# A change to a kernel

A Trainium2 kernel in raw Bass. Each change is traced through the code before it is run; then its result is given, and at the end why.

## The inputs

From the reference program:

~~~python
kernel_name = 'mk_adaln_d2_jaxref_r8_20d611'
~~~

The reference program's inputs, by name, type and shape:

~~~text
L0_attn_x: float32 [8, 256, 256]
L0_attn_Wq: float32 [256, 256]
L0_attn_Wk: float32 [256, 64]
L0_attn_Wv: float32 [256, 64]
L0_attn_Wo: float32 [256, 256]
L0_ffn_W1: float32 [1024, 256]
L0_ffn_W2: float32 [256, 1024]
L0_ffn_W3: float32 [1024, 256]
L0_c: float32 [8, 256]
L0_wmod: float32 [256, 1536]
L1_attn_Wq: float32 [256, 2048]
L1_attn_bq: float32 [2048]
L1_attn_Wk: float32 [256, 128]
L1_attn_bk: float32 [128]
L1_attn_Wv: float32 [256, 128]
L1_attn_bv: float32 [128]
L1_attn_Wo: float32 [2048, 256]
L1_attn_bo: float32 [256]
L1_ffn_gate_w: float32 [16, 256]
L1_ffn_w13: float32 [16, 352, 256]
L1_ffn_w2: float32 [16, 256, 176]
L1_ffn_sw13: float32 [704, 256]
L1_ffn_sw2: float32 [256, 352]
L1_c: float32 [8, 256]
L1_wmod: float32 [256, 1536]
~~~

## The kernel

This version passes the check below. Parts that the changes do not touch are left out, as marked.

~~~python
from contextlib import ExitStack
import concourse.bass as bass
from concourse import mybir
import numpy as np
F32 = mybir.dt.float32
F32R = mybir.dt.float32r
BF16 = mybir.dt.bfloat16
I32 = mybir.dt.int32
ALU = mybir.AluOpType
ACT = mybir.ActivationFunctionType
AX = mybir.AxisListType
P = 128
NB = 8
# ... lines 14 to 22 left out
EXP = 16
# ... lines 24 to 107 left out
def wait(eng, sem, b, per, n):
    v = b * per + n
    if isinstance(v, int) and v <= 0:
        return
    eng.wait_ge(sem, v)
# ... lines 113 to 120 left out
    def __call__(self, eng, ins, hold=True):
# ... lines 122 to 143 left out
def adaln_two_layers(nc, x, consts, routeb, routef, padrows, cT, wmod, wq, wk, wv, wo, w13, w2, wk1, wv1, bcol1, wo1,
                     bo1, gate, moe, gate_rows, xs, acc, out):
    ctx = ExitStack()
    with ctx:
        def sb(name, shape, dt=F32):
            return ctx.enter_context(nc.sbuf_tensor(name, shape, dt))
        def sem(name):
            return ctx.enter_context(nc.semaphore(name))
        XA = sb("residual", [P, NB * TT, D])
        IDT = sb("ident", [P, P])
        def aliased(name, shape, dt=F32):
            with nc.sbuf_tensor(name, shape, dt) as t:
# ... lines 156 to 181 left out
        CNT = sb("r_counts", [P, NB + 1, EXP], BF16)
# ... lines 183 to 189 left out
        with nc.sbuf_tensor("tile_onehot", [P, NT, EXP], BF16) as OH, nc.sbuf_tensor("tile_y", [P, 4, D], F32) as YS, \
                nc.sbuf_tensor("tile_index", [P, NT], I32) as IX:
# ... lines 192 to 200 left out
        TRI1 = sb("rank_rows", [P, 2 * P], BF16)
# ... lines 202 to 230 left out
        def s0(name, shape, dt=F32):
            return layer0.enter_context(nc.sbuf_tensor(name, shape, dt))
# ... lines 233 to 248 left out
        WO = s0("wo", [P, KC, D])
# ... lines 250 to 269 left out
        with nc.sbuf_tensor("route_tables", [P, F_ALL - F_ROW], F32) as RFL, \
                nc.sbuf_tensor("tile_compare", [P, EXP, EXP], F32) as CMP, nc.sbuf_tensor("tile_weight", [P, NT], F32) as CC:
            pass
        L1B = sb("attn1", [P, 3, T])
        KT1, VT1, OT1 = L1B[:, 0, :], L1B[:, 1, :], L1B[:, 0, :]
        V1 = L1B[:, 2, :].rearrange("p (i d) -> p i d", i=TT)
        PT1 = HTT[0]
        P1 = XN[0]
        SM = sb("softmax1", [P, 8])
        NM1, NMB1, DEN1, RDN1 = SM[:, 0:2], SM[:, 2:4], SM[:, 4:6], SM[:, 6:8]
        HR = sb("token_rows", [P, 2, TT, ROW])
        XT = HR[:, :, :, :].rearrange("p a t c -> p (a t) c")
        PS = ctx.enter_context(nc.psum_tensor("psum", [P, 8, 512], F32))
        SPA = PS[:, 0:2, :].rearrange("p b n -> p (b n)")
        SPB = PS[:, 2, :]
        ring = [PS[:, i, :] for i in range(4)]
        OP = PS[:, 4, :]
        GUP = [PS[:, 5, :], PS[:, 6, :]]
        FO = PS[:, 7, :]
        CTX = [OP, ring[3]]
        B_MOD = [(ring[0], ring[1], ring[2]), (GUP[0], GUP[1], FO)]
        B_MODT = [ring[3], GUP[0]]
        B_Q, B_K, B_V = (ring[0], OP), GUP[0], ring[3]
        B_KST, B_QST = ring[1], (ring[3], ring[0], ring[3], ring[3])
        B_MAX = (ring[1], ring[0], ring[2], OP)
        B_NMT = ring[3]
        B_OT = (ring[1], ring[2], ring[3], OP)
        B_XNT, B_CTXT, B_WO = ring[0], ring[1], ring[2]
        BK = [PS[:, i, :] for i in range(8)]
        B_H2, B_RT = BK[3], BK[4]
        RANK = B_RT[:, 2 * EXP:4 * EXP]
        COUNT = B_RT[:, 4 * EXP:5 * EXP]
        ld_mod1, ld_selqk = sem("ld_mod1"), sem("ld_sel_qk")
        (ld_x, ld_consts, ld_w0, ld_w13, ld_w2, ld_mod, ld_wo1, ld_rest, ld_early) = (
            sem(n) for n in ("ld_x", "ld_constants", "ld_attn0", "ld_w13", "ld_w2raw", "ld_mod", "ld_wo1raw",
                             "ld_rest", "ld_moe_early"))
        LOTS = RAWS[1:5]
        ld_late = [sem(f"ld_moe_late{i}") for i in range(len(LOTS))]
        ld_shared, ld_last, ld_route, rows_ready = (sem(n) for n in (
            "ld_moe_shared", "ld_moe_last", "ld_route", "rows_ready"))
        ld_tile = [sem(f"ld_tile{i}") for i in range(4)]
        ld_acc = [sem(f"ld_acc{i}") for i in range(NB // 2)]
        sh_stored = [sem(f"shared_stored{i}") for i in range(2)]
        sent = [sem(f"rows_sent{i}") for i in range(2)]
        added = [sem(f"added{i}") for i in range(2)]
        gates_stored, out_stored = sem("gates_stored"), sem("out_stored")
        dve_setup, pool_setup, act_setup = sem("dve_setup"), sem("pool_setup"), sem("act_setup")
        (cs_ready, mod_ps, mod_sb, modT_ps, modc_ready, gr_ready, w2_ps, w2_ping, w2_done, w2_split, w13_split,
         wo1_done, wo1_ps, consts_ready, late_high, early_done) = (sem(n) for n in (
            "cond_ready", "mod_in_psum", "mod_in_sbuf", "modT_in_psum", "mod_cols_ready", "gate_rows_ready",
            "w2_in_psum", "w2_evacuated", "w2_ready", "w2_split", "w13_split", "wo1_ready", "wo1_in_psum", "consts_ready",
            "late_high", "early_done"))
        late_low = sem("late_low")
        def names(which):
            some = ("gate_in", "mv", "rstd", "xn", "xnT", "hT", "x_done") + (("hT_split",) if which == "f" else ())
            return {n: sem(f"{n}_{which}") for n in some}
        L = dict(attn=names("a"), ffn=names("f"))
        def nth(layer, b):
            return b if layer == 0 else NB + b
        G0 = NB * HT
        s = {n: sem(n) for n in (
            "q_ps", "k_ps", "v_ps", "rope_done", "qk_rot", "qk_high", "qk_split", "v_done", "kst_ps", "kst_done", "qst_ps",
            "qst_act", "s_ps", "max_done", "nm_split", "nmT_ps", "nmT_done",
            "st_ps", "exp_done", "masked", "pv_ps", "o_done", "oT_ps", "ctx_done", "ctxT_ps", "ctxT_done",
            "wo_ps", "wo_read",
            "gu_ps", "tanh", "hid", "high", "low", "down_used", "ffn0_read",
            "act1", "hidT_ps", "y1_done",
            "xT_ps", "x_high", "x_low", "weighted", "tab_ready", "onehot",
            "kv1_ps", "kv1_done", "v1T_ps", "v1_done", "s1_ps", "nmb1", "exp1", "p1_norm", "pT1_ps", "pT1_done",
            "o1_ps", "o1_done", "wo1_ps", "wo1_read",
            "lg_ps", "lmax", "lexp", "row_ps", "row_done", "row_set", "selected", "rank_ps", "placed", "count_ps",
            "tail_dve", "tail_pool")}
        ch = {k: sem("steps_" + k) for k in ("dve_a0", "dve_f0", "dve_b", "pool_t", "dve_na", "dve_nf", "pool_a", "pool_f")}
        rows_in = [sem(f"rows_in{c}") for c in range(2)]
        mod_cols_in = [sem(f"mod_cols_in_{w}") for w in "af"]
        turns = {e: sem("turns_" + e) for e in ("dve", "pe", "pool")}
        def xtile(b, tt):
            if isinstance(b, int):
                return XA[:, b * TT + tt, :]
            return XA[:, bass.ds(b * TT + tt, 1), :].rearrange("p a d -> p (a d)")
        def xboth(b):
            return XA[:, b * TT:(b + 1) * TT, :] if isinstance(b, int) else XA[:, bass.ds(b * TT, TT), :]
        def layer0_turns(eng, turn):
            turn(0, None, 1)
            turn(1, 0, 2)
            with eng.Fori(2, NB - 1) as i:
                turn(i, i - 1, i + 1)
            turn(NB - 1, NB - 2, None)
        def before(jf):
            return None if jf is None or (isinstance(jf, int) and jf == 0) else jf - 1
        PE0_MAX = {0: [("gu", 1)], 1: [("gu", 2)], 2: [("down", 0), ("gu", 3)], 3: [("down", 1)], 4: [("gu", 4)]}
        PE0_CTX = {0: [("down", 2)], 1: [("gu", 5)], 2: [("down", 3)], 3: [("down", 4)], 4: [("gu", 6)]}
        DVE0 = {0: 0, 1: 1, 2: 2, 3: 3}
        DVE0_CTX = {0: 5, 3: 6}
        ACT0_CTX = {1: [("high", 4), ("tanh", 5)], 2: [("high", 5)], 4: [("tanh", 6)], 5: [("high", 6)]}
        POOL0_CTX = {1: 4, 3: 5, 6: 6}
        STEPS_PE = {2: "xnT", 4: "kv", 6: "scores", 10: "probsT", 12: "ctx", 14: "wo"}
        STEPS_ACT = {3: "modulate", 5: "kv", 7: "v", 8: "exp", 11: "probsT", 13: "ctx"}
        STEPS_DVE = {0: "mean", 1: "norm", 7: "max", 9: "softmax", 15: "wo", 16: "mean2", 18: "mean_next"}
        STEPS_POOL = {0: "rstd", 16: "rstd2", 18: "rstd_next"}
        SLOTS = [(n // 8, n % 8) for n in range(8, 11 + 2 * NSH + 1)]
        def shared_at(t, k, after):
            n = 8 * t + k - 11 - after
            return n // 2 if n >= 0 and n % 2 == 0 and n // 2 < NSH else None
        def late_at(t, k):
            n = EARLY + 3 * (t - 1) + {0: 0, 4: 1, 6: 2}.get(k, 99)
            return n if n < 2 * 13 else None
        LAST_AT = [8, 10, 12, 14, 16, 18]
        LAST_USED = 32
        POOL_TAIL = [2, 5]
        DVE_TAIL = [b for b in range(NB) if b not in POOL_TAIL]
        block = ctx.enter_context(nc.Block())
        @block.sync
        def _(sp):
            sp.dma_start(CT[:, :, :, :], cT).then_inc(ld_x, 16)
            sp.dma_start(XA[:, 0:TT, :], x[0:T, :].rearrange("(n p) d -> p n d", p=P)).then_inc(ld_x, 16)
            sp.dma_start(WMOD[:, 0, :, :], wmod[:, 0, :, :]).then_inc(ld_mod, 16)
            sp.dma_start(CON[:, :], consts[:, 0:C_ALL]).then_inc(ld_consts, 16)
            sp.dma_start(IDT[:, :], consts[:, C_ID:C_ID + P]).then_inc(ld_consts, 16)
            sp.dma_start(W2RAW, w2).then_inc(ld_w2, 16)
            sp.dma_start(WK[:, :, :, :], wk).then_inc(ld_w0, 16)
            sp.dma_start(WV[:, :, :], wv).then_inc(ld_w0, 16)
            sp.dma_start(WQ[:, :, :, :], wq).then_inc(ld_w0, 16)
            sp.dma_start(SELQK, consts[:, S_Q:S_ALL]).then_inc(ld_selqk, 16)
            sp.dma_start(WMOD[:, 1, :, :], wmod[:, 1, :, :]).then_inc(ld_mod1, 16)
            sp.dma_start(W13RAW[:, :, :, :], w13).then_inc(ld_w13, 16)
            sp.dma_start(WO[:, :, :], wo).then_inc(ld_rest, 16)
            sp.dma_start(XA[:, TT:NB * TT, :], x[T:NB * T, :].rearrange("(n p) d -> p n d", p=P)).then_inc(ld_rest, 16)
            sp.dma_start(WK1[:, :, :], wk1).then_inc(ld_rest, 16)
            sp.dma_start(WV1[:, :, :], wv1).then_inc(ld_rest, 16)
            sp.dma_start(BC1[:, :], bcol1).then_inc(ld_rest, 16)
            sp.dma_start(BO1[:, :], spread(bo1.rearrange("(a d) -> a d", a=1), 0, P)).then_inc(ld_rest, 16)
            sp.dma_start(GW[:, :, :], gate).then_inc(ld_rest, 16)
            sp.dma_start(TRI1[:, :], routeb.bitcast(BF16)).then_inc(ld_route, 16)
            sp.dma_start(RF[:, :], routef[:, 0:F_ROW]).then_inc(ld_route, 16)
            def store_gates(l):
                sp.wait_ge(gr_ready, l + 1)
                sp.dma_start(gate_rows[l], GR[:, :, :]).then_inc(gates_stored, 16)
# ... lines 408 to 492 left out
        def _(po):
# ... lines 494 to 572 left out
            def send(b, k0, k1):
                par = b % 2
                po.wait_ge(s["placed"], b + 1)
                po.wait_ge(s["row_done"], b + 1)
                po.wait_ge(s["row_set"], b + 1)
# ... lines 578 to 612 left out
        def _(act):
# ... lines 614 to 648 left out
            def modulate(layer, which, b, bank):
# ... lines 650 to 652 left out
                wait(act, m["xnT"], nth(layer, b), 1, 1)
# ... lines 654 to 770 left out
            def chain(what, b):
                if what == "modulate":
                    modulate(1, "attn", b, ring[0])
                if what == "modulate2":
                    modulate(1, "ffn", b, B_H2)
                if what == "kv":
                    wait(act, s["kv1_ps"], b, 1, 1)
                    nc.scalar.activation(KT1, ring[1][:, 0:T], ACT.Identity, bias=BC1[:, 0:1]).then_inc(s["kv1_done"], 1)
                    nc.scalar.activation(VT1, ring[1][:, T:2 * T], ACT.Identity, bias=BC1[:, 1:2]).then_inc(s["kv1_done"], 1)
                if what == "v":
                    wait(act, s["v1T_ps"], b, 1, 1)
                    nc.scalar.activation(V1.rearrange("p i d -> p (i d)"), ring[2][:, 0:T], ACT.Copy).then_inc(s["v1_done"], 1)
                if what == "exp":
                    wait(act, s["nmb1"], b, 1, 1)
                    for tt in range(TT):
                        nc.scalar.activation(P1[:, tt, :], ring[0][:, tt * T:(tt + 1) * T], ACT.Exp, scale=SC1,
                                             bias=NMB1[:, tt:tt + 1], accum_out=DEN1[:, tt:tt + 1]).then_inc(s["exp1"], 1)
                if what == "probsT":
                    wait(act, s["pT1_ps"], b, 1, 1)
                    nc.scalar.activation(PT1[:, :, :].rearrange("p i t -> p (i t)"), ring[2], ACT.Copy).then_inc(s["pT1_done"], 1)
                if what == "ctx":
                    wait(act, s["o1_ps"], b, 1, 1)
                    nc.scalar.activation(OT1, ring[1][:, 0:T], ACT.Copy).then_inc(s["o1_done"], 1)
                if what == "route":
                    wait(act, s["lmax"], b, 1, 1)
                    for tt in range(TT):
                        nc.scalar.activation(SE[:, tt, :], B_RT[:, tt * EXP:(tt + 1) * EXP], ACT.Exp, bias=LMX[:, tt:tt + 1],
                                             accum_out=ZZ[:, tt:tt + 1]).then_inc(s["lexp"], 1)
# ... lines 799 to 801 left out
            for i in range(3 * HT):
# ... lines 803 to 807 left out
                chain(STEPS_ACT.get(i), 0)
# ... lines 809 to 816 left out
            def copy_row(b):
                act.wait_ge(s["row_ps"], b + 1)
                if b >= 2:
                    act.wait_ge(sent[b % 2], 16 * TT * TOPK * (b // 2))
                nc.scalar.activation(HR[:, b % 2, :, 0:D], B_H2.rearrange("p (t d) -> p t d", t=TT), ACT.Copy)\
                    .then_inc(s["row_done"], 1)
            for t, k in SLOTS:
                first, second = (t if t < NB else None), (t - 1 if t <= NB else None)
                if first is not None and k in (1, 2, 3, 4):
                    chain({1: "modulate", 2: "kv", 3: "v", 4: "exp"}[k], first)
                if second is not None:
                    if k == 1:
                        chain("modulate2", second)
                        split2(second)
                    if k == 2:
                        copy_row(second)
                    if k == 3:
                        chain("route", second)
# ... lines 835 to 843 left out
                if first is not None and k in (5, 6):
                    chain({5: "probsT", 6: "ctx"}[k], first)
# ... lines 846 to 869 left out
        def _(dve):
# ... lines 871 to 899 left out
            def norm(layer, which, b):
# ... lines 901 to 904 left out
                wait(dve, m["xnT"], nth(layer, b), 1, 0)
# ... lines 906 to 1115 left out
            step(dve.memset(CNT[:, 0, :], 0.0))
            step(dve.memset(HR[:, :, :, :], 0.0))
            dve.wait_ge(ld_route, 32)
            def gated(q):
                hid, bank = HB[q % 3][:, 0:INNER], BK[g_bank(q)]
                dve.wait_ge(s["tanh"], G0 + q + 1)
                dve.scalar_tensor_tensor(hid, hid, 1.0, bank[:, 0:INNER], ALU.add, ALU.mult).then_inc(s["act1"], 1)
                dve.wait_ge(s["act1"], q + 1)
                if q < NSH:
                    dve.tensor_tensor(hid, hid, bank[:, INNER:WIDE], ALU.mult).then_inc(s["hid"], 1)
                else:
                    i = q - NSH
                    dve.wait_ge(s["weighted"], i + 1)
                    dve.scalar_tensor_tensor(hid, hid, CC[:, i:i + 1], bank[:, INNER:WIDE], ALU.mult, ALU.mult)\
                        .then_inc(s["hid"], 1)
            def tile_low(q):
                dve.wait_ge(s["high"], G0 + q + 1)
                hi, ps = HH[q % 3][0:HK, :].bitcast(F32), BK[h_bank(q)][0:HK, 0:T]
                if q < NSH:
                    dve.scalar_tensor_tensor(HL[q % 3][0:HK, :], ps, 0.5, hi, ALU.mult, ALU.subtract).then_inc(s["low"], 1)
                else:
                    dve.tensor_tensor(HL[q % 3][0:HK, :], ps, hi, ALU.subtract).then_inc(s["low"], 1)
            def late_low_half(n, done):
                dve.wait_ge(late_high, done)
                dve.tensor_tensor(WALL[:, n, 1, :], raw_half(n), WALL[:, n, 0, :].bitcast(F32), ALU.subtract)\
                    .then_inc(late_low, 1)
            def max2(b):
                wait(dve, s["lg_ps"], b, 1, 1)
                dve.tensor_reduce(LMX[:, :], B_RT[:, 0:TT * EXP].rearrange("p (t e) -> p t e", t=TT), AX.X, ALU.max,
                                  negate=True).then_inc(s["lmax"], 1)
            def route(b, st):
                wait(dve, s["lexp"], b, TT, TT)
                st(dve, dve.reciprocal(RZ[:, :], ZZ[:, :]))
                for tt in range(TT):
                    ins = dve.tensor_scalar(S18[:, tt, 0:EXP], SE[:, tt, :], RZ[:, tt:tt + 1], None, ALU.mult)
                st(dve, ins)
                for tt in range(TT):
                    ins = dve.max(M8[:, tt, :], S18[:, tt, 0:EXP])
                st(dve, ins)
                st(dve, dve.memset(M8[:, :, TOPK:8], -1.0))
                for tt in range(TT):
                    ins = dve.match_replace(RP[:, tt, :], M8[:, tt, :], S18[:, tt, :], -2.0)
                st(dve, ins)
            def route2(b, st):
                st(dve, dve.tensor_scalar(SEL[:, :, :], RP[:, :, 0:EXP], -1.5, None, ALU.is_lt))
                st(dve, dve.tensor_tensor(SC[:, :], SEL[:, 0, :], SEL[:, 1, :], ALU.add))
                dve.tensor_tensor(CNT[:, b + 1, :], CNT[:, b, :], SC[:, :], ALU.add).then_inc(s["selected"], 1)
                st(dve, dve.tensor_tensor(CW[:, :, :], S18[:, :, 0:EXP], SEL[:, :, :], ALU.mult))
                st(dve, dve.tensor_reduce(WS[:, :], CW[:, :, :], AX.X, ALU.add))
                st(dve, dve.tensor_scalar(WS[:, :], WS[:, :], 1e-20, None, ALU.add))
                st(dve, dve.reciprocal(WS[:, :], WS[:, :]))
                if b >= 2:
                    dve.wait_ge(sent[b % 2], 16 * TT * TOPK * (b // 2))
                for tt in range(TT):
                    row = HR[:, b % 2, tt, :]
                    dve.tensor_copy(row[:, C_IDX:C_IDX + 1], RF[:, F_TOK + TT * b + tt:F_TOK + TT * b + tt + 1])
                    ins = dve.tensor_scalar(row[:, C_W:C_W + EXP], CW[:, tt, :], WS[:, tt:tt + 1], 0.5, ALU.mult, ALU.mult)
                ins.then_inc(s["row_set"], 1)
            def place(b, st):
                dve.wait_ge(s["rank_ps"], b + 1)
                base = spread(RF[:, F_BASE:F_BASE + EXP].rearrange("p (a e) -> p a e", a=1), 1, TT)
                st(dve, dve.tensor_tensor(PO[:, :, :], RANK.rearrange("p (t e) -> p t e", t=TT), base, ALU.add))
                st(dve, dve.tensor_tensor(PO[:, :, :], PO[:, :, :], SEL[:, :, :], ALU.mult))
                for tt in range(TT):
                    ins = dve.max(MP[:, tt, :], PO[:, tt, :])
                st(dve, ins)
                dve.tensor_scalar(IDX[b % 2][:, :, :], MP[:, :, :], -1.0, None, ALU.add).then_inc(s["placed"], 1)
            def tables(st):
                dve.wait_ge(s["count_ps"], 1)
                dve.wait_ge(ld_route, 48)
                off = F_ROW
                step_ = RFL[:, F_STEP - off:F_STEP - off + EXP].rearrange("p (a j) -> p a j", a=1)
                lt = RFL[:, F_LT - off:F_LT - off + EXP * EXP].rearrange("p (e f) -> p e f", e=EXP)
                col = RFL[:, F_COL - off:F_COL - off + 1]
                tiles, ends, starts, done = (TE[:, i, :] for i in range(4))
                st(dve, dve.tensor_tensor(CMP[:, :, :], spread(COUNT.rearrange("p (e a) -> p e a", a=1), 2, EXP),
                                          spread(step_, 1, EXP), ALU.is_gt))
                st(dve, dve.tensor_reduce(tiles, CMP[:, :, :], AX.X, ALU.add))
                st(dve, dve.tensor_tensor(CMP[:, :, :], spread(tiles.rearrange("p (a e) -> p a e", a=1), 1, EXP), lt, ALU.mult))
                st(dve, dve.tensor_reduce(ends, CMP[:, :, :], AX.X, ALU.add))
                st(dve, dve.tensor_tensor(starts, ends, tiles, ALU.subtract))
                st(dve, dve.tensor_scalar(done, ends, col, None, ALU.is_le))
                st(dve, dve.tensor_reduce(TS[:, 0:1], done, AX.X, ALU.add))
                st(dve, dve.tensor_tensor(done, done, tiles, ALU.mult))
                st(dve, dve.tensor_reduce(TS[:, 1:2], done, AX.X, ALU.add))
                st(dve, dve.tensor_scalar(TS[:, 2:3], TS[:, 0:1], float(REGION // P), col, ALU.mult, ALU.add))
                st(dve, dve.tensor_tensor(TS[:, 2:3], TS[:, 2:3], TS[:, 1:2], ALU.subtract))
                st(dve, dve.tensor_scalar(TAB[:, 0:1], TS[:, 2:3], float(P), float(EXP * REGION), ALU.mult, ALU.min))
                dve.tensor_scalar(TAB[:, 1:2], TS[:, 0:1], float(EXP - 1), None, ALU.min).then_inc(s["tab_ready"], 1)
            def onehot(st):
                at = spread(RFL[:, 0:NT].rearrange("p (i a) -> p i a", a=1), 2, EXP)
                ends, starts = (spread(TE[:, i:i + 1, :], 1, NT) for i in (1, 2))
                st(dve, dve.tensor_tensor(OH[:, :, :], at, starts, ALU.is_ge))
                st(dve, dve.tensor_tensor(OHT, at, ends, ALU.is_ge))
                dve.tensor_tensor(OH[:, :, :], OH[:, :, :], OHT, ALU.subtract).then_inc(s["onehot"], 1)
                dve.wait_ge(s["onehot"], 1)
            def chain(what, b):
                if what == "mean":
                    mean(1, "attn", b)
                if what == "norm":
                    norm(1, "attn", b)
                if what == "max":
                    wait(dve, s["s1_ps"], b, 1, 1)
                    order(dve, dve.tensor_reduce(NM1, ring[0].rearrange("p (t i) -> p t i", t=TT), AX.X, ALU.max, negate=True))
                    dve.tensor_scalar(NMB1, NM1, SC1, None, ALU.mult).then_inc(s["nmb1"], 1)
                if what == "softmax":
                    wait(dve, s["exp1"], b, TT, TT)
                    order(dve, dve.reciprocal(RDN1, DEN1))
                    for tt in range(TT):
                        ins = dve.tensor_scalar(P1[:, tt, :], P1[:, tt, :], RDN1[:, tt:tt + 1], None, ALU.mult)
                    ins.then_inc(s["p1_norm"], 1)
                if what == "wo":
                    residual(1, "attn", b, ring[0], XN[0][:, :, :], order, "wo1_ps", 1, "wo1_read", bias=BO1)
                if what == "mean2":
                    mean(1, "ffn", b)
                if what == "norm2":
                    norm(1, "ffn", b)
                if what == "max2":
                    max2(b)
                if what == "mean_next":
                    mean(1, "attn", b + 1)
            f0.start(NB - 1)
            mean(0, "ffn", NB - 1)
            norm(0, "ffn", NB - 1)
            residual0(NB - 2)
            low_hT(0, NB - 1)
            for i in range(3 * HT):
                if i % 3 == 1:
                    hidden0(NB - 1, i // 3)
                chain(STEPS_DVE.get(i), 0)
            residual0(NB - 1)
            for n in range(SH_AT, HALVES):
                late_low_half(n, n - SH_AT + 1)
            for t, k in SLOTS:
                first, second = (t if t < NB else None), (t - 1 if t <= NB else None)
                if k == 0 and first is not None:
                    chain("norm", first)
                if second is not None:
                    if k == 0:
                        chain("norm2", second)
                    if k == 2:
                        low_hT(1, second)
                    if k == 3:
                        max2(second)
                    if k == 4:
                        route(second, order)
                    if k == 7:
                        place(second, order)
                        if second == NB - 1:
# ... lines 1265 to 1272 left out
                if k == 5 and second is not None:
                    route2(second, order)
                if first is not None:
                    if k == 3:
                        chain("max", first)
                    if k == 4:
                        chain("softmax", first)
                    if k == 5 and first + 1 < NB:
                        chain("mean", first + 1)
                    if k == 7:
                        chain("wo", first)
                        chain("mean2", first)
# ... lines 1285 to 1316 left out
        def _(pe):
            mm = nc.tensor.matmul
            def xnT(layer, which, b, bank):
# ... lines 1320 to 1326 left out
                ins.then_inc(m["xnT"], 1)
            def product3(out, terms, low_ready=None):
                first = True
                for mi, wi in ((0, 0), (0, 1), (1, 0)):
                    if mi == 1 and low_ready is not None:
                        low_ready()
                    for n, (w, m) in enumerate(terms):
                        last = mi == 1 and n == len(terms) - 1
                        ins = mm(out, w[wi], m[mi], start=first, stop=last)
                        first = False
                return ins
            def mod_rows(l, c):
                for k in range(KC):
                    ins = mm(B_MOD[l][c][0:NB, :], CS[:, l, k, :], WMOD[:, l, k, c * 512:(c + 1) * 512],
# ... lines 1341 to 1357 left out
            xnT(0, "attn", 0, B_XNT)
            pe.wait_ge(ld_w2, 16)
            for a in range(HT):
                ins = mm(PS[:, 4 + a // 2, (a % 2) * D:(a % 2 + 1) * D], had, W2RAW[:, a, :], start=True, stop=True)
# ... lines 1362 to 1376 left out
            def down(b, j, low, used, read, per, W):
# ... lines 1378 to 1382 left out
                for tt in range(TT):
                    for n, (hid, w) in enumerate(((HH, W[0]), (HH, W[1]), (HL, W[0]))):
                        ins = mm(FO[:, tt * D:(tt + 1) * D], hid[slot(j, per)[0]][:, tt * P:(tt + 1) * P], w,
# ... lines 1386 to 1388 left out
            def proj_q(b, c):
                for h in range(2):
                    for k in range(KC):
                        ins = mm(B_Q[c][:, h * T:(h + 1) * T], WQ[:, k, h, c * P:(c + 1) * P], HTT[0][:, k, :],
                                 start=(k == 0), stop=(k == KC - 1))
                ins.then_inc(s["q_ps"], 1)
            def proj_k(b):
                wait(pe, L["attn"]["hT"], b, 1, 1)
                for h in range(2):
                    for k in range(KC):
                        ins = mm(B_K[0:64, h * T:(h + 1) * T], WK[:, k, h, :], HTT[0][:, k, :],
                                 start=(k == 0), stop=(k == KC - 1))
                ins.then_inc(s["k_ps"], 1)
            def proj_v(b):
                if isinstance(b, int) and b == 0:
                    pe.wait_ge(modc_ready, 1)
                for tt in range(TT):
                    for k in range(KC):
                        ins = mm(B_V[:, tt * 64:(tt + 1) * 64], HTT[0][:, k, tt * P:(tt + 1) * P], WV[:, k, :],
# ... lines 1408 to 1411 left out
            def turn0(ia, jf, nxt):
# ... lines 1413 to 1420 left out
                if ia is not None:
# ... lines 1422 to 1427 left out
                    for c in range(2):
                        for hl, src in enumerate((QH, QL)):
                            ins = mm(B_KST[:, c * T:(c + 1) * T], SELK[0:64, c, hl, :], src[0:64, 2, :],
                                     start=(hl == 0), stop=(hl == 1))
                    ins.then_inc(s["kst_ps"], 1)
                    def q_stack(m):
# ... lines 1434 to 1438 left out
                        for r2 in range(2):
                            for hl, src in enumerate((QH, QL)):
                                ins = mm(B_QST[m][:, r2 * T:(r2 + 1) * T], SELQ[:, 2 * (m % 2) + r2, hl, :],
# ... lines 1442 to 1446 left out
                    if jf is not None:
                        wait(pe, s["hid"], jf, HT, 0)
                        xnT(0, "ffn", jf, GUP[1])
# ... lines 1450 to 1456 left out
                    def scores(n):
# ... lines 1458 to 1461 left out
                        for gg in range(4):
# ... lines 1463 to 1474 left out
                            mm(bank, IDB[:, :], spread(mk, 1, heads), start=True, stop=False, skip_group_check=True)
                        for r in range(heads):
                            for gg in range(4):
                                R = slice(32 * gg, 32 * gg + 3 * DH)
                                if u == 0:
                                    ins = mm(B_MAX[gg][:, r * P:(r + 1) * P], QST[R, c, r, 0:P], KST[R, c, 0:P],
                                             start=False, stop=True, skip_group_check=True)
                                else:
                                    ins = mm(B_MAX[gg][:, r * T:(r + 1) * T], QST[R, c, 2 * u - 2 + r, P:T], KST[R, c, :],
# ... lines 1484 to 1497 left out
                    for n in range(6):
                        scores(n)
# ... lines 1500 to 1513 left out
                    def pv(g):
# ... lines 1515 to 1519 left out
                        for r in range(REP):
                            mm(o[32 * r:32 * r + 32, :], VA[:, 0, g, :], pr[:, r * T:(r + 1) * T], start=True, stop=False,
                               skip_group_check=True)
                        for r in range(REP):
                            ins = mm(o[32 * r:32 * r + 32, P:T], VA[:, 1, g, :], pr[:, 4 * T + r * P:4 * T + (r + 1) * P],
                                     start=False, stop=True, skip_group_check=True)
                        ins.then_inc(s["pv_ps"], 1)
                    for g in range(KV):
# ... lines 1528 to 1533 left out
                        for i in range(2):
                            ins = mm(SPA[:, i * 512:(i + 1) * 512], KST[R, c, 0:P], QST[R, c, 2 * i:2 * i + 2, :],
# ... lines 1536 to 1539 left out
                        mm(SPB, KST[R, c, P:T], QST[R, c, :, P:T], start=True, stop=True).then_inc(s["st_ps"], 1)
# ... lines 1541 to 1544 left out
                        if isinstance(b, int) and b == 0 and g >= KV // 2:
                            if g == KV // 2:
                                pe.wait_ge(ld_wo1, 16)
                            for h in range((g - KV // 2) * 4, (g - KV // 2) * 4 + 4):
                                ins = mm(FO[:, 0:D], ident, WO1RAW[:, h, :], start=(h == 0), stop=(h == HEADS1 - 1))
                            if h == HEADS1 - 1:
                                ins.then_inc(wo1_ps, 1)
                    if nxt is not None:
                        wait(pe, s["exp_done"], b, 2 * KV, 2 * KV - 1)
                        xnT(0, "attn", nxt, B_XNT)
# ... lines 1555 to 1583 left out
                    for tt in range(TT):
                        for k in range(KC):
                            ins = mm(B_WO[:, tt * D:(tt + 1) * D], CXT[:, k, tt * P:(tt + 1) * P], WO[:, k, :],
# ... lines 1587 to 1591 left out
            def terms(out, x, w):
                n = 0
                for xs_, ws in ((0, 0), (0, 1), (1, 0)):
                    for k in range(KC):
                        ins = mm(out, x(k, xs_), w(k, ws), start=(n == 0), stop=(n == 5))
# ... lines 1597 to 1618 left out
                        .rearrange("p a n -> p (a n)")
                terms(bank, x, w).then_inc(s["gu_ps"], 1)
            def hid_back(q):
                pe.wait_ge(s["hid"], G0 + q + 1)
                b = same_bank(q, h_bank)
                if b >= 0:
                    pe.wait_ge(s["low"], G0 + b + 1)
                for k in range(2):
                    ins = nc.tensor.transpose(BK[h_bank(q)][0:HK, k * P:(k + 1) * P], HB[q % 3][:, k * HK:(k + 1) * HK], ident)
                ins.then_inc(s["hidT_ps"], 1)
            def tile_down(q, expert):
                pe.wait_ge(s["low"], G0 + q + 1)
                b = same_bank(q, y_bank)
                if b >= 0:
                    pe.wait_ge(s["y1_done"], b + 1)
                x = lambda k, lo: (HL if lo else HH)[q % 3][0:HK, k * P:(k + 1) * P]
                if q < NSH:
                    half = q % 2
                    w = lambda k, lo: WALL[0:HK, SH_AT + 2 * half + k, lo, WIDE:WCOLS]
                else:
                    w = lambda k, lo: WE[0:HK, bass.ds(expert, 1), (2 * k + lo) * WCOLS + WIDE:(2 * k + lo + 1) * WCOLS]\
                        .rearrange("p a n -> p (a n)")
                terms(BK[y_bank(q)][:, 0:D], x, w).then_inc(s["down_used"], 1)
            def chain(what, b):
                H = HTT[0]
                if what == "xnT":
                    wait(pe, s["wo1_read"], b, 1, 0)
                    xnT(1, "attn", b, ring[0])
                if what == "kv":
                    wait(pe, L["attn"]["hT"], NB + b, 1, 1)
                    for w, W in enumerate((WK1, WV1)):
                        for k in range(KC):
                            ins = mm(ring[1][:, w * T:(w + 1) * T], W[:, k, :], H[:, k, :], start=(k == 0), stop=(k == KC - 1))
                    ins.then_inc(s["kv1_ps"], 1)
                if what == "scores":
                    wait(pe, s["kv1_done"], b, 2, 2)
                    for i in range(TT):
                        ins = nc.tensor.transpose(ring[2][:, i * P:(i + 1) * P], VT1[:, i * P:(i + 1) * P], ident)
                    ins.then_inc(s["v1T_ps"], 1)
                    for tt in range(TT):
                        ins = mm(ring[0][:, tt * T:(tt + 1) * T], VT1[:, tt * P:(tt + 1) * P], KT1, start=True, stop=True)
                    ins.then_inc(s["s1_ps"], 1)
                if what == "probsT":
                    wait(pe, s["p1_norm"], b, 1, 1)
                    wait(pe, s["v1_done"], b, 1, 1)
                    for i in range(TT):
                        for tt in range(TT):
                            ins = nc.tensor.transpose(ring[2][:, i * T + tt * P:i * T + (tt + 1) * P],
                                                      P1[:, tt, i * P:(i + 1) * P], ident)
                    ins.then_inc(s["pT1_ps"], 1)
                if what == "ctx":
                    wait(pe, s["pT1_done"], b, 1, 1)
                    for i in range(TT):
                        ins = mm(ring[1][:, 0:T], V1[:, i, :], PT1[:, i, :], start=(i == 0), stop=(i == TT - 1))
                    ins.then_inc(s["o1_ps"], 1)
                if what == "wo":
                    wait(pe, s["o1_done"], b, 1, 1)
                    for tt in range(TT):
                        ins = mm(ring[0][:, tt * D:(tt + 1) * D], OT1[:, tt * P:(tt + 1) * P], WO1[:, :], start=True, stop=True)
                    ins.then_inc(s["wo1_ps"], 1)
                if what == "xnT2":
                    wait(pe, s["row_done"], b, 1, 0)
                    xnT(1, "ffn", b, B_H2)
                if what == "logits":
                    wait(pe, L["ffn"]["hT"], NB + b, 1, 1)
                    wait(pe, s["lexp"], b, TT, 0)
                    for tt in range(TT):
                        for k in range(KC):
                            ins = mm(B_RT[:, tt * EXP:(tt + 1) * EXP], HTT[1][:, k, tt * P:(tt + 1) * P], GW[:, k, :],
                                     start=(k == 0), stop=(k == KC - 1))
                    ins.then_inc(s["lg_ps"], 1)
                    for tt in range(TT):
                        for k in range(KC):
                            ins = nc.tensor.transpose(B_H2[:, tt * D + k * P:tt * D + (k + 1) * P],
                                                      HTT[1][:, k, tt * P:(tt + 1) * P], ident)
                    ins.then_inc(s["row_ps"], 1)
                if what == "rank":
                    wait(pe, s["selected"], b, 1, 1)
                    wait(pe, s["placed"], b, 1, 0)
                    if b == 0:
                        pe.wait_ge(ld_route, 32)
                    for tt in range(TT):
                        at = RANK[:, tt * EXP:(tt + 1) * EXP]
                        mm(at, TRI1[:, 0:P], SEL[:, tt, :], start=True, stop=False)
                        if tt == 1:
                            mm(at, TRI1[:, P:2 * P], SEL[:, 0, :], start=False, stop=False)
                        ins = mm(at, TRI1[:, P:2 * P], CNT[:, b, :], start=False, stop=True)
                    ins.then_inc(s["rank_ps"], 1)
                    if b == NB - 1:
                        mm(COUNT, TRI1[:, P:2 * P], CNT[:, NB, :], start=True, stop=True).then_inc(s["count_ps"], 1)
            pe.wait_ge(wo1_done, 1)
            down0(NB - 2, HT - 3)
            down0(NB - 2, HT - 2)
            down0(NB - 2, HT - 1)
            xnT(0, "ffn", NB - 1, GUP[1])
            gu0(NB - 1, 0)
            pe.wait_ge(s["wo_read"], NB)
            for i in range(3 * HT):
                j = i // 3
                if i % 3 == 0 and j + 1 < HT:
                    gu0(NB - 1, j + 1)
                if i % 3 == 1 and j > 0:
                    down0(NB - 1, j - 1)
                chain(STEPS_PE.get(i), 0)
# ... lines 1723 to 1745 stand in the diff
                    pe.wait_ge(s["x_low"], i - 1)
                for k in range(KC):
                    ins = nc.tensor.transpose(BK[i % 2][:, k * P:(k + 1) * P], XT[:, i % 4, k * P:(k + 1) * P], ident)
                ins.then_inc(s["xT_ps"], 1)
            pe.wait_ge(s["tab_ready"], 1)
            experts = {}
            for i in range(-2, NT + 1):
                if i + 2 < NT:
                    experts[i + 2] = pe.value_load(TAB[i + 2:i + 3, 1:2], min_val=0, max_val=EXP - 1)
                    xT(i + 2)
                if i == -1:
                    pe.wait_ge(late_low, 4 + 2 * 13 - EARLY)
                    pe.wait_ge(early_done, 2 * EARLY)
                if i == LAST_USED:
                    pe.wait_ge(late_low, 4 + HALVES - EARLY)
                if 0 <= i + 1 < NT:
                    gate_up(NSH + i + 1, experts[i + 1])
                if 0 <= i < NT:
                    hid_back(NSH + i)
                if 0 <= i - 1:
                    tile_down(NSH + i - 1, experts.pop(i - 1))
def kernel(**inputs):
    import concourse.bacc as bacc
    from concourse.bass_utils import run_bass_kernel_spmd
    nc = bacc.Bacc("TRN2", target_bir_lowering=False, num_devices=1)
    a = {k: np.asarray(v) for k, v in inputs.items()}
    def swapped(w):
        w = w.reshape(D, -1, 2, DH // 2)
        return w[:, :, ::-1, :].reshape(D, -1)
    def rows(*parts):
        w = np.stack(parts)
        return w.reshape(len(parts), -1, P, w.shape[-1]).transpose(2, 1, 0, 3)
    def one(w):
        return rows(w)[:, :, 0, :]
    w13 = np.concatenate([a["L1_ffn_w13"], a["L1_ffn_sw13"].reshape(2, 2, INNER, D).transpose(1, 0, 2, 3)
                          .reshape(2, WIDE, D)])
    down = np.concatenate([a["L1_ffn_w2"], a["L1_ffn_sw2"].reshape(D, 2, INNER).transpose(1, 0, 2)])
    halves = np.zeros((EXP + 2, KC, P, WCOLS), w13.dtype)
    halves[:, :, :, 0:WIDE] = w13.transpose(0, 2, 1).reshape(EXP + 2, KC, P, WIDE)
    halves[:, :, 0:HK, WIDE:] = down.transpose(0, 2, 1).reshape(EXP + 2, KC, HK, D)
    routeb, routef, padrows = route_constants()
    arrays = {
        "x": a["L0_attn_x"].reshape(NB * T, D),
        "consts": shape_constants(),
        "routeb": routeb,
        "routef": routef,
        "padrows": padrows,
        "cT": rows(a["L0_c"].T, a["L1_c"].T).transpose(0, 2, 1, 3),
        "wmod": rows(a["L0_wmod"], a["L1_wmod"]).transpose(0, 2, 1, 3),
        "wq": rows(a["L0_attn_Wq"], swapped(a["L0_attn_Wq"])),
        "wk": rows(a["L0_attn_Wk"], swapped(a["L0_attn_Wk"])),
        "wv": one(a["L0_attn_Wv"]),
        "wo": one(a["L0_attn_Wo"]),
        "w13": rows(a["L0_ffn_W1"].T, a["L0_ffn_W3"].T),
        "w2": one(a["L0_ffn_W2"].T),
        "wk1": one(a["L1_attn_Wk"]),
        "wv1": one(a["L1_attn_Wv"]),
        "bcol1": np.stack([a["L1_attn_bk"], a["L1_attn_bv"]], axis=1),
        "wo1": one(a["L1_attn_Wo"]),
        "bo1": a["L1_attn_bo"],
        "gate": one(a["L1_ffn_gate_w"].T),
        "moe": halves.reshape(HALVES + 4, P, WCOLS).transpose(1, 0, 2),
    }
# ... lines 1809 to 1817 left out
~~~

## The check

Each version is built for the chip and then run in the instruction-level simulator with its race detector on. The run must end, and the outputs must be finite and agree with the reference within bounds. A version can fail by a data race, a semaphore race, a deadlock, NaN or inf, wrong values, a read of memory that it has not written, or a refusal by the build. The simulator fills memory that was never written with NaN and refuses most reads of bytes that still belong to an earlier tile. The race detector takes semaphore waits and drains, with what follows from them, as order. Queue order serves between TensorE's matmuls and transposes, except in the row-tile case below; on another engine it does not order a compute instruction's write after an earlier compute instruction's read, whatever the distance. It also counts as data races, when nothing orders them, two engines on one PSUM bank and 32-partition quadrant, reads included; two matmuls from different row tiles of one tiling mode into one bank and quadrant; and two Pool instructions in which different Q7 cores both read or both write the same 16 partitions, the cores being counted from each operand's start partition. A wait on an engine's compute instruction covers its earlier compute instructions. Most reads of SBUF or PSUM bytes last written under another tensor's name are refused, padding included.

## Change 1, to the kernel above

~~~diff
--- before.py
+++ after.py
@@ -1723,23 +1723,21 @@
             down0(NB - 1, HT - 1)
             for t, k in SLOTS:
                 first, second = (t if t < NB else None), (t - 1 if t <= NB else None)
-                if first is not None and k in (1, 2):
-                    chain({1: "xnT", 2: "kv"}[k], first)
-                if second is not None and k in (1, 2):
-                    chain({1: "xnT2", 2: "logits"}[k], second)
                 n = shared_at(t, k, 0)
                 if n is not None:
                     gate_up(n, None)
                 n = shared_at(t, k, 2)
                 if n is not None:
                     tile_down(n, None)
-                if first is not None and k in (3, 5, 6, 7):
-                    chain({3: "scores", 5: "probsT", 6: "ctx", 7: "wo"}[k], first)
-                if second is not None and k == 6:
-                    chain("rank", second)
                 n = shared_at(t, k, 1)
                 if n is not None:
                     hid_back(n)
+                if second is not None and k in (1, 2):
+                    chain({1: "xnT2", 2: "logits"}[k], second)
+                if first is not None and k in (1, 2, 3, 5, 6, 7):
+                    chain({1: "xnT", 2: "kv", 3: "scores", 5: "probsT", 6: "ctx", 7: "wo"}[k], first)
+                if second is not None and k == 6:
+                    chain("rank", second)
             def xT(i):
                 pe.wait_ge(ld_tile[i % 4], 16 * (i // 4 + 1))
                 if i >= 2:
~~~

### Trace

1. The diff has one hunk, in the PE slot loop.
 - The `k in (1, 2)` chains are removed from the head: `xnT`/`kv` (banks 0, 1) and `xnT2`/`logits` (banks 3, 4).
 - `gate_up`, then `tile_down`, now open each slot.
 - The chains `scores`, `probsT`, `ctx`, `wo` and `rank` move below `hid_back`.
 - `hid_back` moves above every chain, and the `second` chain at k = 1, 2 now precedes the `first` chain. No wait is deleted and no address changes.

2. Slots. `shared_at` puts `gate_up(q)` at 8t+k = 11+2q, `hid_back(q)` at 12+2q and `tile_down(q)` at 13+2q. So `gate_up` and `tile_down` use odd k, `hid_back` even k.
 - q=0: (1,3), (1,4), (1,5). q=3: (2,1), (2,2), (2,3).
 - The last `SLOTS` entry is 11+2*NSH, exactly `tile_down(NSH-1)`.
 - Relative order among the three shared calls is unchanged, because none crosses a slot.
 - The real order changes are: k=1, `gate_up`/`tile_down` before `xnT`/`xnT2`; k=2, `hid_back` before `kv`/`logits`; k=6, `hid_back` before `ctx`/`rank`; and the first/second swap at k=1, 2. At k=3, 5, 7 the shared calls already came first; k=0 and 4 have no chain.

3. k=1: can `tile_down(q)` wait on something behind `xnT`? It waits `s["low"]`, from DVE `tile_low`, which waits `s["high"]`, raised by ACT in unprinted lines. ACT at k=1 first runs `modulate` and `modulate2`, both needing PE's `xnT`. A `high` issued after them in that slot would hang. The kernel before the change bounds this: at k=3 PE ran `tile_down` before `scores`, while ACT's `chain("v")` at the loop head waits `v1T_ps` from `scores`. A `high` after that chain in the same slot would already hang, so with uniform slotting it comes an earlier slot. On DVE at k=1 no chain is printed. `tile_low` is therefore not behind `xnT` there.

4. k=1: `gate_up(4b+3)` reads block b's transposed activations, and `split2(b+1)` and `low_hT` later overwrite them. Previously `xnT2` preceded this `gate_up`; now the read is issued before `xnT2`, so the ordering only grows stronger. Its bank waits concern earlier tiles.

5. k=2: can `hid_back(q)` wait on ACT work stuck behind `kv`? It waits `hid` from `gated(q)`, which waits `tanh`. ACT at k=2 runs `chain("kv")`, then `copy_row`, waiting on `kv1_ps` and `row_ps`, both now behind `hid_back`. If `tanh` sat in slot k=2 this would hang. If it sits in the `gate_up` slot (k=1, after `modulate2`), its inputs are `xnT`, `xnT2` and `gate_up`, all issued at k=1, and the wait is met. The ACT tanh lines are left out, so the offset is not visible. DVE at k=2 has `low_hT(1, second)`, fed by ACT's k=1 work, so `gated` is free there.

6. k=6: ACT's unprinted lines stand before `chain("ctx")`, so tanh from k=5 precedes the `o1_ps` wait if it is issued there. DVE has no chain printed at k=6; `route2` at k=5 needs `route` and, for b >= 2, `sent` of an earlier block, and `place` waits `rank_ps` at k=7, after PE's k=6. No printed wait closes a cycle.

7. First/second swap. `xnT2` waits `row_done` of the previous block, from an earlier `copy_row`, plus normalised input from DVE's k=0 (`norm`, then `norm2`). It does not need `xnT(first)`. `logits` waits the ffn `hT` and old `lexp`. ACT issues `modulate` before `modulate2`, and PE supplies both transposes before k=2, so neither order blocks.

8. Could the swap drop inherited ordering? `kv`'s wait on attn `hT` came before `logits`, but `logits` waits a later ACT compute instruction, and a wait on an engine's compute instruction covers its earlier compute instructions. For `xnT2`, the lost predecessor wait is `wo1_read`, which guards `ring[0]`, not bank 3; bank 3 is covered by `row_done`.

9. `rank` keeps `selected` and `placed`; bank 4's other writer `logits` stays at k=2, before it on the same queue. TensorE matmuls complete in program order by the Trainium skill's tensor-engine page, so PE against PE holds.

10. Edges: at t=8 `first` is None, and at t=9 both are None; only shared calls run. The chains are counted by block and remain one each.

11. The riskiest access is `hid_back` at k=2 ahead of `kv`: its wait `s["hid"], G0 + q + 1` must be reachable without `kv1_ps`. The printed producers allow this with tanh in the slot of `gate_up`; the deciding ACT line is unprinted. No printed line shows a cycle or lost wait, so a pass is forecast, with deadlock the main residue.

Verdict before the run: it passes the check (chance of passing: 77 in 100).

### Result

The version failed with a data race.

~~~text
PsumBankConflict: PSUM bank conflict (core 0): DVE READ(psum) and the earlier PE WRITE(psum) both use PSUM bank 4, partitions 0-31, and nothing orders them: the earlier instruction is PE instruction #3899 and engine DVE is only synchronized with PE instructions through #3898.
Prior Instruction I-12835 :  PE Matmult out=[dt.float32@psum_set+2112:[[4096, 128], [1, 16]]] in=[dt.bfloat16@r_counts_set+128:[[144, 128], [1, 16]], dt.bfloat16@rank_rows_set+128:[[256, 128], [1, 128]]] start_tensor_calc=True stop_tensor_calc=True tile_size=(128, 128) tile_position=(0, 0)  update:S[count_ps]++1
Current Instruction I-8171 : DVE TensorTensor wait:S[rank_ps]>=8 out=[dt.float32@r_place_set:[[32, 128], [1, 32]]] in=[dt.float32@psum_set+2080:[[4096, 128], [1, 32]], dt.float32@route_base_set:[[32, 128], [0, 2], [1, 16]]] op=AluOpType.add  update:S[steps_dve_b]++1
~~~

## Trying a fix

The DVE add waiting for `rank_ps` >= 8 is the first instruction of `place(7)`. It reads `RANK` in bank 4. PE instruction #3899 is the `COUNT` matmul, with `count_ps`, issued after the rank matmul #3898 that raises `rank_ps`; it writes the same bank, so the wait stops one instruction short. Before the change `hid_back` followed `rank` at t=8, k=6. Likely the slot's `tile_low`, through `high` and `hidT_ps`, gave DVE an order past #3899 before `place` at k=7. Moving `hid_back` above `rank` removed that accidental cover. A repair can order the last `place` after `COUNT`. A `count_ps` wait there supplies this and keeps the new slot order; the other printed chains write no bank again after its reader's semaphore.

~~~diff
--- before.py
+++ after.py
@@ -1174,4 +1174,6 @@
             def place(b, st):
                 dve.wait_ge(s["rank_ps"], b + 1)
+                if b == NB - 1:
+                    dve.wait_ge(s["count_ps"], 1)
                 base = spread(RF[:, F_BASE:F_BASE + EXP].rearrange("p (a e) -> p a e", a=1), 1, TT)
                 st(dve, dve.tensor_tensor(PO[:, :, :], RANK.rearrange("p (t e) -> p t e", t=TT), base, ALU.add))
~~~

For block 7 the DVE read now starts after `COUNT` completes. PE issues `COUNT` directly after the last rank matmul, and its operands are already covered by `selected`, so the wait closes no cycle. `tables` waits for the same count of 1 and no semaphore total changes. Earlier blocks write no `COUNT`. The remaining risk is another order that the moved `hid_back` used to lend to left-out ACT, DVE or Pool lines. Chance of passing: 88 in 100.

The patched version passed the check.

The pass confirms that ordering `place(7)` after `COUNT` removes the conflict, though the patched version was not run on a chip. The wait cures the fault and keeps the whole change. By the printed code, issuing `COUNT` before the first rank matmul of block 7 would also mend it; that was not run. Just before the matmul that raises `rank_ps` would be too late: that matmul still accumulates into `RANK`, and the `start=True` of `COUNT` would clear the bank's written-bits, so the matmul would overwrite the partial sum. That `tile_low` gave the earlier cover remains a guess at left-out lines.

## Why change 1 failed

The rule that decides the case stands in the check: two engines on one PSUM bank and 32-partition quadrant conflict, reads included, so separate columns for `RANK` and `COUNT` do not help. Before the change, the wait in `tile_low` after `hid_back` likely protected the read; its slot is not printed.

On a chip the hazard is real: the Trainium skill's PSUM page says such overlap raises `PSUM_COLLISION` and mostly corrupts the read.

The trace in hindsight. Step 9 went wrong: it tested bank 4 only between TensorE instructions, named `logits` as the other writer, and never set `COUNT` against DVE's read of `RANK`. Step 8 did ask about "inherited ordering", but only for the first/second swap. Step 6 took the move of `hid_back` ahead of `rank` as a deadlock question alone.

Step 10 looked at the edges without asking what the last block adds: at t=8 `second` is 7, so `rank` and `COUNT` run at (8,6). Step 11 named the wrong risk: it put `hid_back` at k=2 first and deadlock as the main residue, while the fault was a data race from the move at k=6.

The printed code showed the weakness: `place` waits `rank_ps`, while `COUNT` raises `count_ps` afterwards in the same `B_RT`, and the call of `place(7)` has no printed wait on `count_ps` before it. The change moved `hid_back`, whose results lead to a DVE wait, in front of `COUNT`. That sufficed to doubt the pass.

To carry over. When a change moves a TensorE call from after to before a PSUM write, check whether another engine's read of that bank was ordered only by a later semaphore from the moved call. Compare the waits that stand before the read on its engine, and what follows from them, with each write to the same bank and 32-partition quadrant that could overlap the read, other columns included.
